# A change to a kernel

A Trainium2 kernel in raw Bass. Each change is traced through the code before it is run; then its result is given, and at the end why.

## The inputs

From the reference program:

~~~python
kernel_name = 'mk_gnn_resnorm_d4_gnn_r32_0b03c5'
~~~

The reference program's inputs, by name, type and shape:

~~~text
x: float32 [3125, 16]
src: int32 [100000]
dst: int32 [100000]
edge_attr_16: float32 [100000, 16]
edge_attr_2: float32 [100000, 2]
edge_attr_3: float32 [100000, 3]
edge_attr_48: float32 [100000, 48]
L1_gnn_fc0_w1: float32 [48, 48]
L1_gnn_fc0_b1: float32 [48]
L1_gnn_fc0_w2: float32 [48, 320]
L1_gnn_fc0_b2: float32 [320]
L1_gnn_fc1_w1: float32 [48, 48]
L1_gnn_fc1_b1: float32 [48]
L1_gnn_fc1_w2: float32 [48, 320]
L1_gnn_fc1_b2: float32 [320]
L1_gnn_bn0_gs: float32 [16]
L1_gnn_bn0_bs: float32 [16]
L1_gnn_bn0_gv: float32 [4]
L1_gnn_bn1_gs: float32 [16]
L1_gnn_bn1_bs: float32 [16]
L2_gnn_W_enet: float32 [2, 256]
L2_gnn_b_enet: float32 [256]
L2_gnn_W_root: float32 [16, 16]
L2_gnn_bias: float32 [16]
L2_gnn_gamma: float32 [16]
L2_gnn_beta: float32 [16]
L3_gnn_W1: float32 [16, 16]
L3_gnn_b1: float32 [16]
L3_gnn_W2: float32 [16, 16]
L3_gnn_b2: float32 [16]
~~~

## The kernel

This version passes the check below. Parts that the changes do not touch are left out, as marked.

~~~python
from contextlib import ExitStack
import concourse.bass as bass
from concourse import mybir
ALU = mybir.AluOpType
ACT = mybir.ActivationFunctionType
AX = mybir.AxisListType
F32 = mybir.dt.float32
BF16 = mybir.dt.bfloat16
F16 = mybir.dt.float16
I32 = mybir.dt.int32
F32R = mybir.dt.float32r
RMAX = bass.bass_isa.ReduceOp.max
P = 128
N = 3125
E = 100000
D = 16
NB = -(-N // P)
NP_ = NB * P
T = 8
SUP = T * P
NSUP = 98
EP = NSUP * SUP
PAIRS = NSUP // 2
EK = 48
NV = 4
MJ = D + NV
MF = D + 3 * NV
EPS = 1e-5
DUMP = NP_ - 1
NC = 5
NH = NB // NC
CW = NC * P
AT = 7
WPAIR = [[6, 6], [2, 6]]
EH = 64
GP = 3
OA = 5
PT = T - GP
MID = NP_ // 2
R = 4
ROUNDS = NSUP // R
MP = [2 * (MF + 1), 2 * D]
QUADS = PAIRS // 2
GW = NH * 3 * D
AW = NH * D
ABANK = 512 // AW
EW = 6 * D
EBANK = 512 // EW
BIAS = NB - 1
assert PAIRS % 2 == 1 and NSUP % 2 == 0 and NSUP % R == 2 and EP >= E and NP_ > N
def repeat(ap, axis, n):
    wide = ap.unsqueeze(axis)
    shape = list(wide.shape)
    shape[axis] = n
    return wide.broadcast_to(shape)
def build(nc, a):
    with ExitStack() as ctx:
        def sb(name, shape, dt=F32):
            return ctx.enter_context(nc.sbuf_tensor(name, shape, dt))
        def sem(name):
            return ctx.enter_context(nc.semaphore(name))
        with nc.sbuf_tensor("big", [P, 2, T, NH * MP[0]], F32R) as big, nc.sbuf_tensor("oh5", [P, 2, T, CW], F32R) as oh5:
            pass
        oht = sb("oht", [P, 2, NC, SUP], BF16)
        mk = sb("mk", [P, 2, T, GW], BF16)
        mkf = mk[:, :, :, :].rearrange("p b t n -> p b (t n)").bitcast(F32)[:, :, 0:T * AW]\
            .rearrange("p b (t n) -> p b t n", t=T)
        rest = sb("rest", [P, 2 * T * (NH * MP[0] + CW) - NC * SUP - T * GW])
        iota_h = rest[:, 0:NP_ // 2].bitcast(F16)
        REST0 = NP_ // 2 + R * SUP // 2
        VW = R * 2 * T * (3 * D + 2) // 2
# ... lines 72 to 83 left out
        src_h = sb("src_h", [P, NSUP, T])
# ... lines 85 to 93 left out
        iota_f = sb("iota_f", [P, NP_])
# ... lines 95 to 115 left out
        oh_h = sb("oh_h", [P, 2, T, NH])
# ... lines 117 to 121 left out
        vb = eat[:, :, 0:SUP // 2].bitcast(F16)
        pid_c = sb("pid_c", [P, NC])
# ... lines 124 to 164 left out
        ps = ctx.enter_context(nc.psum_tensor("ps", [P, 8, 512], F32))
        psf = ps[:, :, :].rearrange("p b n -> p (b n)")
        TBANK = [0, 1, 2, 3, 4, 6, 7]
# ... lines 168 to 214 left out
        g_in = {p: [sem(f"g_in{p}_{b}") for b in range(2 if p < 3 else R)] for p in (2, 3, 4)}
# ... lines 216 to 220 left out
        gm_done = {p: sem(f"gm_done{p}") for p in (2, 3, 4)}
        mk_done = {p: sem(f"mk_done{p}") for p in (2, 3, 4)}
# ... lines 223 to 241 left out
        tabs = [nc.dram_tensor(f"table{p}", (NP_, w), F32, kind="Internal").ap()
                for p, w in enumerate([D, MF, D, 3 * D // 2, 3 * D // 2])]
        tabw = [D, MF, D, 3 * D // 2, 3 * D // 2]
        vtab = nc.dram_tensor("vtab", (NSUP, SUP), F16, kind="Internal").ap()
# ... lines 246 to 256 left out
        def load_window(eng, s, table=None):
            word = eng.value_load((win if table is None else table)[0:1, bass.ds(s, 1)], min_val=0, max_val=(1 << 23) - 1)
            lo = eng.snap(word & 31, min_val=0, max_val=NB - 1)
            hi = eng.snap((word >> 5) & 31, min_val=1, max_val=NB)
            off = eng.snap(word >> 10, min_val=0, max_val=4096)
            return lo, hi, off
        @block.sync
        def _(sp):
# ... lines 265 to 279 left out
            for i, n in enumerate(["gs0", "bs0", "gv0", "gs1", "bs1", "bias", "gamma", "beta", "gb1"]):
                k = a[n].shape[0]
                sp.dma_start(par[:, i, 0:k], a[n].rearrange("(o k) -> o k", o=1).broadcast_to([P, k])).then_inc(s_par, 16)
            sp.dma_start(c2[:, :], a["gb2"].rearrange("(o k) -> o k", o=1).broadcast_to([P, D])).then_inc(s_par, 16)
            def store_table(p):
                sp.wait_ge(s_tabr, p + 1)
                rows = tab[:, :, 0:tabw[p]] if p < 3 else tabbf
                sp.dma_start(tabs[p].rearrange("(q p) f -> p q f", p=P), rows).then_inc(s_tab, 16)
            def load_idx(p, b, s):
                sp.dma_start(idx[:, b, :], gidxv[p][bass.ds(s, 1), :, :].rearrange("o p t -> p (o t)")).then_inc(idx_in[p][b], 16)
            def load_eat(l, b, s):
                sp.dma_start(eat[0:2 * EK, b, 0:SUP // 2], a["eat"][bass.ds(s, 1), :, :].rearrange("o k n -> k (o n)")).then_inc(eat_in[l][b], 16)
            for p in range(2):
                for b in range(2):
# ... lines 294 to 301 left out
                if p == 1:
                    sp.wait_ge(s_rowv, 1)
                    sp.dma_start(vtab, row_v).then_inc(s_vtab, 16)
                with sp.Fori(1, PAIRS) as i:
                    for b in range(2):
# ... lines 307 to 311 left out
            def load_vb(p, k, s):
                sp.dma_start(vb[:, k, :], vtab[bass.ds(s, 1), :].broadcast_to([P, SUP])).then_inc(vb_in[p][k], 16)
            def refill(p, i, k):
                sp.wait_ge(g_in[p][k], i * 16 * T)
                load_idx(p, k, i * 4 + 2 * k)
                sp.wait_ge(oht_done[p], (i * 2 + k - 1) * NC)
                load_vb(p, k, i * 4 + 2 * k + 1)
            sp.wait_ge(h_mm[1], NSUP)
            for k in range(2):
                load_vb(2, k, 2 * k + 1)
                for h in range(2):
                    sp.wait_ge(gl_in[1][k][h], PAIRS * 16 * (T // 2))
                load_idx(2, k, 2 * k)
            store_table(2)
            with sp.Fori(1, QUADS) as i:
                for k in range(2):
                    refill(2, i, k)
            refill(2, QUADS, 0)
            def load_tail(p, b, s):
                sp.dma_start(vb[:, b, 0:PT * P], vtab[bass.ds(s, 1), GP * P:SUP].broadcast_to([P, PT * P]))\
                    .then_inc(vb_in[p][b], 16)
            for p in (3, 4):
                sp.wait_ge(oht_done[p - 1], (PAIRS if p == 3 else NSUP) * NC)
                for b in range(2):
                    load_tail(p, b, b)
                for r in range(R):
                    if p == 3 and r < 2:
                        sp.wait_ge(g_in[2][r], (QUADS + 1 - r) * 16 * T)
                    elif p == 4:
                        sp.wait_ge(g_in[3][r], (ROUNDS + (1 if r < 2 else 0)) * 16 * GP)
                    load_idx(p, r, r)
                store_table(p)
                def refill_ring(i, r, more):
                    s = i * R + r
                    if more:
                        sp.wait_ge(g_in[p][r], (i + 1) * 16 * GP)
                        load_idx(p, r, s + R)
                    sp.wait_ge(oht_done[p], s * NC + NC)
                    load_tail(p, r % 2, s + 2)
                with sp.Fori(0, ROUNDS - 1) as i:
                    for r in range(R):
                        refill_ring(i, r, True)
                for r in range(R):
                    refill_ring(ROUNDS - 1, r, r < 2)
            sp.wait_ge(s_fin, 1)
            full = N // P
            sp.dma_start(a["out"][0:full * P, :].rearrange("(q p) f -> p q f", p=P), x[:, 0:full, :]).then_inc(s_out, 16)
            sp.dma_start(a["out"][full * P:N, :], x[0:N - full * P, full, :]).then_inc(s_out, 16)
            sp.wait_ge(s_out, 32)
            sp.wait_ge(s_tab, 16 * 5)
        @block.gpsimd
        def _(pool):
            nc.gpsimd.iota(iota_i[:, :], [[1, NP_]], base=0, channel_multiplier=0).then_inc(s_iota, 1)
            nc.gpsimd.iota(pid_i[:, :], [[0, 1]], base=0, channel_multiplier=1).then_inc(s_iota, 1)
# ... lines 366 to 369 left out
            def rest_of(j, r):
                pool.wait_ge(ea_hi, j + 1)
                nc.gpsimd.tensor_tensor(ea16[:, r, :, :, :], ea16[:, r, :, :, :], vals[:, r, :, :, 0:D],
                                        ALU.subtract).then_inc(ea_rest, 1)
            def low_part(j, r):
                pool.wait_ge(ea_mid, j + 1)
                nc.gpsimd.tensor_tensor(vals[:, r, :, :, 2 * D + 1:3 * D + 1], ea16[:, r, :, :, :],
                                        vals[:, r, :, :, D + 1:2 * D + 1], ALU.subtract).then_inc(ea_lo, 1)
            rest_of(0, 0)
            with pool.Fori(0, PAIRS // R) as i:
                for r in range(R):
                    rest_of(i * R + (r + 1), (r + 1) % R)
                    low_part(i * R + r, r)
            low_part(PAIRS - 1, 0)
            def gather(p, b, seen):
                pool.sem_inc(s_step, 1)
                pool.wait_ge(idx_in[p][b], seen * 16)
                pool.sem_inc(s_step, 1)
                for t in range(T if p == 2 else GP):
                    nc.gpsimd.indirect_dma_start(
                        out=(gb if p == 2 else gr)[:, b, t, 0:tabw[p]], out_offset=None, in_=tabs[p],
                        in_offset=bass.IndirectOffsetOnAxis(ap=idx[:, b, t:t + 1], axis=0)).then_inc(g_in[p][b], 16)
            def gather_half(p, b, seen, h):
                pool.sem_inc(s_step, 1)
                if h == 0:
                    pool.wait_ge(idx_in[p][b], seen * 16)
                    pool.sem_inc(s_step, 1)
                for t in range(h * (T // 2), (h + 1) * (T // 2)):
                    nc.gpsimd.indirect_dma_start(
                        out=gb[:, b, t, 0:tabw[p]], out_offset=None, in_=tabs[p],
                        in_offset=bass.IndirectOffsetOnAxis(ap=idx[:, b, t:t + 1], axis=0)).then_inc(gl_in[p][b][h], 16)
            for p in range(2):
                pool.wait_ge(s_tab, 16 * (p + 1))
                for b in range(2):
                    for h in range(2):
                        gather_half(p, b, 1, h)
                with pool.Fori(1, PAIRS) as i:
# ... lines 407 to 410 left out
            def gather_pair(i, k):
                pool.wait_ge(vp_done, (i * 2 + k) * 6 + 1)
                gather(2, k, i + 1)
# ... lines 414 to 420 left out
                def gather_ring(i, r):
                    pool.wait_ge(sc_done[p], i * R + r + 1)
                    gather(p, r, i + 1)
# ... lines 424 to 429 left out
        def _(act):
            taken = [0]
            def root(out, in_):
                act.wait_ge(s_sqi, taken[0] + 1)
                nc.scalar.activation(out, in_, ACT.Sqrt).then_inc(s_sqo, 1)
                taken[0] += 1
            def node_root():
                root(r1_root[:, :], r1[:, :])
            def stat_root():
                root(sv_root[:, :], sv[:, 0:D])
            def load_pair(i, r):
                act.wait_ge(ea_lo, i * R + r + 1)
                act.sem_inc(s_turn, 1)
                for b in range(2):
                    nc.scalar.dma_start(ea16[:, r, b, :, :].rearrange("p t f -> p (t f)"),
                                        e16[bass.ds(i * 2 * R + 2 * r + b, 1), :, :].rearrange("o p f -> p (o f)")).then_inc(ea_in[r], 16)
            def high_part(j, r, seen):
                act.wait_ge(ea_in[r], seen * 32)
                act.wait_ge(row_used[0], j + 1)
                nc.scalar.activation(vals[:, r, :, :, 0:D], ea16[:, r, :, :, :], ACT.Copy).then_inc(ea_hi, 1)
            def mid_part(j, r):
                act.wait_ge(ea_rest, j + 1)
                nc.scalar.activation(vals[:, r, :, :, D + 1:2 * D + 1], ea16[:, r, :, :, :], ACT.Copy).then_inc(ea_mid, 1)
# ... lines 453 to 475 left out
            for l in range(2):
                def hidden(s, b):
                    act.wait_ge(h_mm[l], s + 1)
                    nc.scalar.activation(ht[0:EH + EK + 1, b, 0:SUP // 2], ps[0:EH + EK + 1, 5, :], ACT.Relu,
                                         bias=b1[l][0:EH + EK + 1, 0:1]).then_inc(h_act[l], 1)
                def source_onehots(s, b, h):
                    t0, t1 = 4 * h, min(4 * h + 4, AT)
                    for t in range(t0, t1):
                        nc.scalar.activation(oh5[:, b, t, :], iota_f[:, 0:CW], ACT.Abs,
                                             bias=src_n[:, bass.ds(s, 1), t]).then_inc(a_abs[l], 1)
                    act.wait_ge(a_abs[l], s * AT + t1)
                    nc.scalar.activation(oh5[:, b, t0:t1, :], oh5[:, b, t0:t1, :].bitcast(F32),
                                         ACT.Relu, bias=ones[:, 0:1], scale=-1.0).then_inc(a_done[l], 1)
                def step(s, b, first, last):
                    if not first:
                        act.wait_ge(sc_mm[l], s * T - 4)
                    source_onehots(s, b, 0)
                    if not last:
                        if not (first and b == 0):
                            act.wait_ge(w_mm[l], s * 4)
                        hidden(s + 1, 1 - b)
                    if not first:
                        act.wait_ge(sc_mm[l], s * T)
                    source_onehots(s, b, 1)
# ... lines 500 to 523 left out
            for p in (3, 4):
                def window_onehots(i, r):
                    s = i * R + r
                    lo, hi, off = load_window(act, s)
                    with act.Fori(lo, hi) as c:
                        c = nc.s_assert_within(c, 0, NB - 1, skip_runtime_bounds_check_because="a block index out of the window table")
                        turn = act.snap((off + c) & (R - 1), min_val=0, max_val=R - 1)
                        act.wait_ge(of_used[p], off + c + 1)
                        act.sem_inc(s_turn, 1)
                        for t in range(OA):
                            oh = oh_f[:, bass.ds(turn, 1), t, :].rearrange("p o n -> p (o n)")
                            nc.scalar.activation(oh, iota_h[:, bass.ds(c * P, P)], ACT.Abs,
                                                 bias=dst_f[:, bass.ds(s, 1), t], scale=-1.0).then_inc(of_abs[p], 1)
                        act.wait_ge(of_abs[p], (off + c) * OA + OA)
                        act.sem_inc(s_turn, 1)
                        oh = oh_f[:, bass.ds(turn, 1), 0:OA, :].rearrange("p o t n -> p (o t n)")
                        nc.scalar.activation(oh, oh, ACT.Relu, bias=ones[:, 0:1], scale=-1.0).then_inc(of_ready[p], 1)
# ... lines 541 to 553 left out
        def _(pe):
            def zero_bank(bk):
                return nc.tensor.matmul(ps[:, bk, :], zeros[:, 0:P], zeros[:, :], start=True, stop=False, skip_group_check=True)
            def pair_windows(w, j, rhs_of, out_of):
                lo, hi, off = load_window(pe, j, win2)
                with pe.Fori(lo, hi) as c:
                    c = nc.s_assert_within(c, 0, NB - 1, skip_runtime_bounds_check_because="a block index out of the window table")
                    out = out_of(c)
                    for h in range(2):
                        pe.wait_ge(oh_ready[w][h], off + c + 1)
                        for t in range(T):
                            mm = nc.tensor.matmul(out, oh_r[:, h, t, :], rhs_of(h, t),
                                                  start=False, stop=False, skip_group_check=True)
                        mm.then_inc(oh_used[w][h], 1)
            def partition_sum(k):
                pe.wait_ge(s_str, k + 1)
                nc.tensor.matmul(ps[:, 5, 0:32], ones[:, :], stat[:, :], start=True, stop=True,
                                 skip_group_check=True).then_inc(s_sts, 1)
            def node_product(k, rows, n, wts):
                F = P // n
# ... lines 574 to 576 left out
                def group_products(j):
                    pe.wait_ge(s_nmc, nm_banks[k] + j + 1)
                    for u in range(4 * j, min(4 * j + 4, groups)):
                        m = min(n, NB - u * n)
                        mm = nc.tensor.matmul(ps[:, 5, 64 + u * n * D:64 + (u * n + m) * D], xt[0:m * F, u, :],
                                              wts[0:m * F, 0:m * D], start=True, stop=True, skip_group_check=True)
                    return mm
# ... lines 584 to 601 left out
            def mean_step(j, r):
                lo, hi, off = load_window(pe, j, win2)
                pe.wait_ge(ea_lo, j + (R + 1))
                with pe.Fori(lo, hi) as c:
                    c = nc.s_assert_within(c, 0, NB - 1, skip_runtime_bounds_check_because="a block index out of the window table")
                    at = pe.snap(c * 64, min_val=0, max_val=(NB - 1) * 64)
                    for h in range(2):
                        pe.wait_ge(oh_ready[0][h], off + c + 1)
                        for t in range(T):
                            mm = nc.tensor.matmul(psf[:, bass.ds(at, 3 * D + 1)], oh_p[:, h, :, t],
                                                  vals[:, r, h, t, 0:3 * D + 1], start=False, stop=False, skip_group_check=True)
                        mm.then_inc(oh_used[0][h], 1)
                nc.tensor.matmul(ps[:, 6, 0:32], zeros[:, 0:P], zeros[:, 0:32], start=True, stop=True)\
                    .then_inc(row_used[0], 1)
# ... lines 616 to 618 left out
            mean_step(PAIRS - 1, 0)
            nc.tensor.matmul(ps[:, 6, 0:32], zeros[:, 0:P], zeros[:, 0:32], start=True, stop=True).then_inc(s_accd, 1)
            pe.wait_ge(s_par, 16 * 21)
            for l in range(2):
                W = NH * MP[l]
# ... lines 624 to 630 left out
                def scatter_tile(s, b, t):
                    if t % 4 == 0:
                        pe.wait_ge(o_done[l], s * 2 + (t // 4 + 1))
                        pe.wait_ge(a_done[l], s * 2 + (t // 4 + 1))
                    if t == AT:
                        pe.wait_ge(l_done[l], s * 2 + 2)
                    for c in range(NC):
                        out = ps[:, c, 0:W] if l == 0 else ps[:, c // 3, (c % 3) * W:(c % 3 + 1) * W]
                        mm = nc.tensor.matmul(out, oh5[:, b, t, c * P:(c + 1) * P], big[:, b, t, 0:W],
                                              start=False, stop=False, skip_group_check=True)
                    mm.then_inc(sc_mm[l], 1)
                def hidden(s, b, n):
                    pe.wait_ge(eat_in[l][b], n * 16)
                    nc.tensor.matmul(ps[:, 5, :], w1[l][:, :], eat[:, b, 0:SUP // 2],
                                     start=True, stop=True).then_inc(h_mm[l], 1)
                def weights(s, b, t, first):
                    if t == 0:
                        pe.wait_ge(h_act[l], s + 1)
                    back = 1 if l == 0 else 2
                    if t % 2 == 0 and not (first and b == 0 and t // 2 < back):
                        pe.wait_ge(p_done[l], s * 4 + (t // 2 + 1 - back))
                    c = t % 2
                    mm = nc.tensor.matmul(ps[:, WPAIR[l][t // 2 % 2] + c, 0:MJ * D],
                                          ht[:, b, (t // 2) * P:(t // 2 + 1) * P], w2[l][:, c, :], start=True, stop=True)
                    if t % 2 == 1:
                        mm.then_inc(w_mm[l], 1)
                def step(s, b, n, first, last):
                    for g in range(T // 2):
                        weights(s, b, 2 * g, first)
                        weights(s, b, 2 * g + 1, first)
                        for t in (2 * g, 2 * g + 1):
                            if t < 4 and not first:
                                scatter_tile(s - 2, b, t + 4)
                            if t >= 4 and not (first and b == 0):
                                scatter_tile(s - 1, 1 - b, t - 4)
                        if g == 2 and not last:
                            pe.wait_ge(h_act[l], s + 1)
                            hidden(s + 1, 1 - b, n + b)
# ... lines 669 to 678 left out
                for t in range(T):
                    scatter_tile(NSUP - 1, 1, t)
                nc.tensor.matmul(ps[:, 7, 0:32], zeros[:, 0:P], zeros[:, 0:32], start=True, stop=True).then_inc(s_accd, 1)
                if l == 0:
                    for k in range(3):
# ... lines 684 to 691 left out
            def gather_rows(j, k, g):
                if g == 0:
                    pe.wait_ge(oht_done[2], j * NC + NC)
                pe.wait_ge(mk_done[2], j * 2 + g + 2)
                for u in range(4):
                    e = (4 * g + u) * P
                    for c in range(NC):
                        for part in range(3):
                            mm = nc.tensor.matmul(ps[:, 5 + g, u * AW:(u + 1) * AW], oht[:, k, c, e:e + P],
                                                  tabk[:, c, part, :, :], start=(c + part == 0),
                                                  stop=(c == NC - 1 and part == 2), skip_group_check=True)
                mm.then_inc(gm_done[2], 1)
            def edge_step(j, i, k, ahead):
                if ahead:
                    gather_rows(j + 1, 1 - k, 0)
                    gather_rows(j + 1, 1 - k, 1)
                pe.wait_ge(vl_done, j * 2 + 4)
                pair_windows(1, j, lambda b, t: v96[:, b, t, :, :].rearrange("p k f -> p (k f)"),
                             lambda c: psf[:, bass.ds(pe.snap(c * EW + ((c * 52) >> 8) * (512 - EBANK * EW),
                                                              min_val=0, max_val=5 * 512 - EW), EW)])
                nc.tensor.matmul(ps[:, 7, 0:32], zeros[:, 0:P], zeros[:, 0:32], start=True, stop=True)\
                    .then_inc(row_used[1], 2)
            gather_rows(0, 0, 0)
# ... lines 715 to 718 left out
            edge_step(PAIRS - 1, QUADS, 0, False)
            nc.tensor.matmul(ps[:, 7, 0:32], zeros[:, 0:P], zeros[:, 0:32], start=True, stop=True).then_inc(s_accd, 1)
            node_product(0, lambda q, m: acc[:, q:q + m, :].rearrange("p q f -> p (q f)"), 2, wst)
            for k in range(5, 7):
                partition_sum(k)
            node_product(1, lambda q, m: x[:, q:q + m, :].rearrange("p q f -> p (q f)"), P // D, gw1)
            for p in (3, 4):
                for bk in range(5):
                    zero_bank(bk)
                pe.wait_ge(s_node, p + 1)
                pe.sem_inc(gm_done[p], 3)
                pe.sem_inc(sc_done[p], R)
                def sums_of(c):
                    at = pe.snap(c * AW + ((c * 43) >> 8) * (512 - ABANK * AW), min_val=0, max_val=5 * 512 - AW)
                    return at
                def gather_tiles(s, b):
                    pe.wait_ge(oht_done[p], s * NC + NC)
                    for g in range(3):
                        pe.wait_ge(mk_done[p], s * 3 + (g + 1))
                        for t in range(2 * g, min(2 * g + 2, PT)):
                            for c in range(NC):
                                mm = nc.tensor.matmul(ps[:, 5 + g, (t % 2) * GW:(t % 2 + 1) * GW],
                                                      oht[:, b, c, t * P:(t + 1) * P], tabc[:, c, :, :],
                                                      start=(c == 0), stop=(c == NC - 1), skip_group_check=True)
                        mm.then_inc(gm_done[p], 1)
                def idle_matmul():
                    return nc.tensor.matmul(ps[:, 4, 480:512], zeros[:, 0:P], zeros[:, 0:32], start=False, stop=False,
                                            skip_group_check=True)
                def scatter_tiles(at, ohs, r):
                    for t in range(T):
                        if t < GP:
                            mm = nc.tensor.matmul(psf[:, bass.ds(at, 3 * D)], ohs(t), gr[:, r, t, 0:3 * D // 2].bitcast(BF16),
                                                  start=False, stop=False, skip_group_check=True)
                        else:
                            for n in range(3):
                                mm = nc.tensor.matmul(psf[:, bass.ds(at, AW)], ohs(t), mk[:, r % 2, t - GP, n * AW:(n + 1) * AW],
                                                      start=False, stop=False, skip_group_check=True)
                    return mm
                def step(i, r, ahead):
                    s = i * R + r
                    if ahead:
                        gather_tiles(s + 1, 1 - r % 2)
                    lo, hi, off = load_window(pe, s)
                    pe.wait_ge(g_in[p][r], (i + 1) * 16 * GP)
                    pe.wait_ge(mk_done[p], s * 3 + 6)
                    with pe.Fori(lo, hi) as c:
                        c = nc.s_assert_within(c, 0, NB - 1, skip_runtime_bounds_check_because="a block index out of the window table")
                        turn = pe.snap((off + c) & (R - 1), min_val=0, max_val=R - 1)
                        pe.wait_ge(of_ready[p], off + c + 1)
                        pe.wait_ge(od_ready[p], off + c + 1)
                        scatter_tiles(sums_of(c), lambda t: oh_f[:, bass.ds(turn, 1), t, :].rearrange("p o n -> p (o n)"), r)                            .then_inc(of_used[p], 1)
                    idle_matmul().then_inc(sc_done[p], 1)
                gather_tiles(0, 0)
                with pe.Fori(0, ROUNDS) as i:
                    for r in range(R):
                        step(i, r, True)
                for r in range(2):
                    step(ROUNDS, r, r == 0)
                idle_matmul().then_inc(s_accd, 1)
                if p == 3:
                    node_product(2, lambda q, m: hh[:, q:q + m, :].rearrange("p q f -> p (q f)"), P // D, gw2)
        @block.vector
        def _(dve):
            V = nc.vector
            chain = [0]
            def link(ins):
                chain[0] += 1
                ins.then_inc(s_dve, 1)
                dve.wait_ge(s_dve, chain[0])
            def bc(ap, n):
                return repeat(ap, len(ap.shape), n)
            roots = [1]
            def square_root(v, root, tmp, k):
                dve.wait_ge(s_sqo, k)
                link(V.tensor_scalar(tmp, root, 1e-30, None, ALU.max))
                link(V.reciprocal(tmp, tmp))
                link(V.tensor_tensor(tmp, tmp, v, ALU.mult))
                link(V.tensor_tensor(root, root, tmp, ALU.add))
                link(V.tensor_scalar(root, root, 0.5, None, ALU.mult))
# ... lines 798 to 844 left out
            V.memset(sm[:, :], 0.0).then_inc(s_setup, 1)
            def one_sup(ap3, s):
                return ap3[:, bass.ds(s, 1), :].rearrange("p o t -> p (o t)")
            def pair_onehots(w, j):
                lo, hi, off = load_window(dve, j, win2)
                with dve.Fori(lo, hi) as c:
                    c = nc.s_assert_within(c, 0, NB - 1, skip_runtime_bounds_check_because="a block index out of the window table")
                    for h in range(2):
                        dve.wait_ge(oh_used[w][h], off + c + 1)
                        cols = repeat(iota_f[:, bass.ds(c * P, P)], 1, T)
                        V.tensor_tensor(oh_r[:, h, :, :], bc(one_sup(dst_f, j * 2 + h), P), cols,
                                        ALU.is_equal).then_inc(oh_ready[w][h], 1)
# ... lines 857 to 870 left out
            def layer_norm(xx):
                link(V.tensor_reduce(r1[:, :], xx, AX.X, ALU.add))
                link(V.tensor_scalar(r1[:, :], r1[:, :], 1.0 / D, None, ALU.mult))
                link(V.tensor_tensor(xx, xx, bc(r1[:, :], D), ALU.subtract))
                link(V.tensor_tensor(t2[:, :, 0:D], xx, xx, ALU.mult))
                link(V.tensor_reduce(r1[:, :], t2[:, :, 0:D], AX.X, ALU.add))
                roots[0] += 1
                V.tensor_scalar(r1[:, :], r1[:, :], 1.0 / D, EPS, ALU.mult, ALU.add).then_inc(s_sqi, 1)
                square_root(r1[:, :], r1_root[:, :], r1_t[:, :], roots[0])
                link(V.reciprocal(r1[:, :], r1_root[:, :]))
                link(V.tensor_tensor(xx, xx, bc(r1[:, :], D), ALU.mult))
            def table_parts(rows):
                link(V.tensor_copy(tabb[:, :, 0, :], rows))
                link(V.tensor_tensor(t2[:, :, 0:D], rows, tabb[:, :, 0, :], ALU.subtract))
                link(V.tensor_copy(tabb[:, :, 1, :], t2[:, :, 0:D]))
                link(V.tensor_tensor(t2[:, :, 0:D], t2[:, :, 0:D], tabb[:, :, 1, :], ALU.subtract))
                link(V.tensor_copy(tabb[:, :, 2, :], t2[:, :, 0:D]))
            stats = [0]
            def node_sum(src, n):
                V.tensor_reduce(stat[:, 0:n], src.rearrange("p q f -> p f q"), AX.X, ALU.add).then_inc(s_str, 1)
                stats[0] += 1
                dve.wait_ge(s_sts, stats[0])
            def over_nodes(ap, f):
                return repeat(ap, 1, NB)
# ... lines 895 to 947 left out
            for l in range(2):
                p = l
                W = MF if l == 0 else D
                L = W + 1 if l == 0 else W
                J_ = MJ if l == 0 else D
                m0 = NV if l == 0 else 0
                def products_of(s, b, g, first):
                    dve.wait_ge(w_mm[l], s * 4 + g + 1)
                    if g % 2 == 0 and not (first and b == 0):
                        dve.wait_ge(r_done[l], s * 2 + (g // 2 - 1))
                    xin = gb[:, b, 2 * g:2 * g + 2, 0:D] if l == 0 else gb[:, b, 2 * g:2 * g + 2, 12:32]
                    k = WPAIR[l][g % 2]
                    wv = ps[:, k:k + 2, 0:MJ * D].rearrange("p t (j i) -> p t j i", j=J_)
                    pv = prod[:, 2 * g:2 * g + 2, :].rearrange("p t (j i) -> p t j i", j=J_)
                    V.tensor_tensor(pv, wv, repeat(xin, 2, J_), ALU.mult).then_inc(p_done[l], 1)
                def reduce_half(s, b, h, first):
                    dve.wait_ge(p_done[l], s * 4 + 2 * h + 2)
                    if not first:
                        dve.wait_ge(m_lo[l], s * 2 + (h - 3))
                    pv = prod[:, 4 * h:4 * h + 4, :].rearrange("p t (j i) -> p t j i", j=J_)
                    V.tensor_reduce(msg[:, b, 4 * h:4 * h + 4, 0:J_], pv, AX.X, ALU.add).then_inc(r_done[l], 1)
                def vectors(s, b, h):
                    dve.wait_ge(r_done[l], s * 2 + h + 1)
                    rh = rhat[:, bass.ds(s, 1), 4 * h:4 * h + 4, :].rearrange("p o t c -> p (o t) c")
                    V.tensor_tensor(msg[:, b, 4 * h:4 * h + 4, MJ:MJ + 12].rearrange("p t (j c) -> p t j c", c=3),
                                    bc(msg[:, b, 4 * h:4 * h + 4, 0:NV], 3), repeat(rh, 2, NV),
                                    ALU.mult).then_inc(q_done[l], 1)
                def split_half(s, b, h, early):
                    if l == 0:
                        dve.wait_ge(q_done[l], s * 2 + h + 1)
                    else:
                        dve.wait_ge(r_done[l], s * 2 + h + 1)
                    if not early:
                        dve.wait_ge(o_done[l], s * 2 + (h - 3))
                    V.tensor_copy(parts[l][:, b, 4 * h:4 * h + 4, 0:W],
                                  msg[:, b, 4 * h:4 * h + 4, m0:m0 + W]).then_inc(m_hi[l], 1)
                def low_half(s, b, h):
                    dve.wait_ge(m_hi[l], s * 2 + h + 1)
                    V.tensor_tensor(parts[l][:, b, 4 * h:4 * h + 4, L:L + W], msg[:, b, 4 * h:4 * h + 4, m0:m0 + W],
                                    parts[l][:, b, 4 * h:4 * h + 4, 0:W].bitcast(F32), ALU.subtract).then_inc(m_lo[l], 1)
                def spread_half(s, b, h, early):
                    dve.wait_ge(l_done[l], s * 2 + 1)
                    dve.wait_ge(m_lo[l], s * 2 + h + 1)
                    if not early:
                        dve.wait_ge(sc_mm[l], s * T + (4 * h - 4))
                    V.tensor_tensor(big[:, b, 4 * h:4 * h + 4, 0:NH * MP[l]].rearrange("p t (h f) -> p t h f", h=NH),
                                    repeat(parts[l][:, b, 4 * h:4 * h + 4, :].bitcast(F32), 2, NH),
                                    bc(oh_h[:, b, 4 * h:4 * h + 4, :], MP[l]), ALU.mult).then_inc(o_done[l], 1)
                def step(s, b, n, first):
                    prior = not (first and b == 0)
                    dve.wait_ge(gl_in[p][b][0], n * 16 * (T // 2))
                    if l == 1:
                        dve.wait_ge(gl_in[p][b][1], n * 16 * (T // 2))
                        rh = rhat[:, bass.ds(s, 1), :, :].rearrange("p o t c -> p (o t) c")
                        V.tensor_tensor(vprod[:, :, :, :], gb[:, b, :, 0:12].rearrange("p t (j c) -> p t j c", c=3),
                                        repeat(rh, 2, NV), ALU.mult).then_inc(q_done[l], 1)
                        dve.wait_ge(q_done[l], s * 2 + 1)
                        V.tensor_reduce(gb[:, b, :, 28:32], vprod[:, :, :, :], AX.X, ALU.add).then_inc(q_done[l], 1)
                        dve.wait_ge(q_done[l], s * 2 + 2)
                    products_of(s, b, 0, first)
                    if prior:
                        split_half(s - 1, 1 - b, 1, first)
                        spread_half(s - 1, 1 - b, 0, first)
                    products_of(s, b, 1, first)
                    if prior:
                        low_half(s - 1, 1 - b, 1)
                    if not first:
                        dve.wait_ge(o_done[l], s * 2 - 2)
                    V.tensor_tensor(oh_h[:, b, :, :], bc(one_sup(src_h, s), NH), repeat(iota_f[:, 0:NH], 1, T),
                                    ALU.is_equal).then_inc(l_done[l], 1)
                    if not first:
                        dve.wait_ge(sc_mm[l], s * T)
                    V.tensor_scalar(oh5[:, b, AT, :], iota_f[:, 0:CW], src_v[:, bass.ds(s, 1), AT], None,
                                    ALU.is_equal).then_inc(l_done[l], 1)
                    reduce_half(s, b, 0, first)
                    dve.wait_ge(gl_in[p][b][1], n * 16 * (T // 2))
                    products_of(s, b, 2, first)
                    if l == 0:
                        vectors(s, b, 0)
                    if prior:
                        spread_half(s - 1, 1 - b, 1, first)
                    products_of(s, b, 3, first)
                    split_half(s, b, 0, first)
                    reduce_half(s, b, 1, first)
                    low_half(s, b, 0)
                    if l == 0:
                        vectors(s, b, 1)
# ... lines 1035 to 1094 left out
            def node_product(k, n, meanwhile):
                F = P // n
# ... lines 1097 to 1113 left out
            def scaled_table(res):
                link(V.tensor_tensor(tab[:, :, 0:D], res, bc(dinv[:, :], D), ALU.mult))
                table_parts(tab[:, :, 0:D])
                dve.sem_inc(s_tabr, 1)
            def source_onehots(j, i, k):
                s = i * 4 + 2 * k + 1
                dve.wait_ge(mk_done[2], j * 2 + 1)
                V.tensor_tensor(oh_h[:, k, :, :], bc(one_sup(src_h, s), NH), repeat(iota_f[:, 0:NH], 1, T),
                                ALU.is_equal).then_inc(hh_done[2], 1)
                dve.wait_ge(gm_done[2], j * 2 + 1)
                dve.wait_ge(vb_in[2][k], (i + 1) * 16)
                for c in range(NC):
                    V.tensor_scalar(oht[:, k, c, :], vb[:, k, :], pid_c[:, c:c + 1], None,
                                    ALU.is_equal).then_inc(oht_done[2], 1)
            def edge_network():
# ... lines 1129 to 1132 left out
                def edge_products(s, b, rows):
                    dve.wait_ge(vl_done, s + 1)
                    for k in range(2):
                        ek = ea2[:, bass.ds(s, 1), :, k].rearrange("p o t -> p (o t)")
                        V.tensor_tensor(v48[:, b, :, k * D:(k + 1) * D], rows, bc(ek, D), ALU.mult).then_inc(vp_done, 1)
                    V.tensor_copy(v48[:, b, :, 2 * D:3 * D], rows).then_inc(vp_done, 1)
                def low_parts(s, b):
                    dve.wait_ge(vp_done, s * 3 + 13)
                    dve.wait_ge(vh_done, s + 1)
                    V.tensor_tensor(v96[:, b, :, 1, :], v48[:, b, :, :], v96[:, b, :, 0, :].bitcast(F32),
                                    ALU.subtract).then_inc(vl_done, 1)
                def select_rows(j, k, g):
                    dve.wait_ge(gm_done[2], j * 2 + g + 4)
                    if g == 0:
                        dve.wait_ge(rd_done, j * 2 + 1)
                        dve.wait_ge(hh_done[2], j + 1)
                    V.tensor_tensor(mkf[:, k, 4 * g:4 * g + 4, :].rearrange("p t (h f) -> p t h f", h=NH),
                                    ps[:, 5 + g, 0:4 * AW].rearrange("p (t h f) -> p t h f", t=4, h=NH),
                                    bc(oh_h[:, k, 4 * g:4 * g + 4, :], D), ALU.mult).then_inc(mk_done[2], 1)
                    dve.wait_ge(mk_done[2], j * 2 + g + 4)
                    if g == 0:
                        dve.wait_ge(vp_done, j * 6 + 4)
                    V.tensor_reduce(gx[:, k, 4 * g:4 * g + 4, :],
                                    mkf[:, k, 4 * g:4 * g + 4, :].rearrange("p t (h f) -> p t f h", h=NH),
                                    AX.X, ALU.add).then_inc(rd_done, 1)
                def step(j, i, k, ahead):
                    s = i * 4 + 2 * k
                    if ahead:
                        source_onehots(j + 1, i + k, 1 - k)
                    dve.wait_ge(g_in[2][k], (i + 1) * 16 * T)
                    edge_products(s, 0, gb[:, k, :, 0:D])
                    select_rows(j, k, 0)
                    low_parts(s, 0)
                    select_rows(j, k, 1)
                    dve.wait_ge(rd_done, j * 2 + 5)
                    edge_products(s + 1, 1, gx[:, k, :, :])
                    low_parts(s + 1, 1)
                    pair_onehots(1, j)
                source_onehots(0, 0, 0)
                with dve.Fori(0, QUADS) as i:
                    for k in range(2):
                        step(i * 2 + k, i, k, True)
                step(PAIRS - 1, QUADS, 0, False)
            def tile_onehots(p, s, b, n, first):
                if not first:
                    dve.wait_ge(mk_done[p], s * 3)
                V.tensor_tensor(oh_h[:, b, 0:PT, :], bc(one_sup(src_h, s)[:, GP:T], NH), repeat(iota_f[:, 0:NH], 1, PT),
                                ALU.is_equal).then_inc(hh_done[p], 1)
                if not first:
                    dve.wait_ge(gm_done[p], s * 3)
                dve.wait_ge(vb_in[p][b], n * 16)
                for c in range(NC):
                    V.tensor_scalar(oht[:, b, c, 0:PT * P], vb[:, b, 0:PT * P], pid_c[:, c:c + 1], None,
                                    ALU.is_equal).then_inc(oht_done[p], 1)
            def convolution(p):
                dve.sem_inc(mk_done[p], 3)
                def select_rows(s, b):
                    dve.wait_ge(sc_done[p], s + 3)
                    dve.wait_ge(hh_done[p], s + 1)
                    for g in range(3):
                        n = min(2, PT - 2 * g)
                        dve.wait_ge(gm_done[p], s * 3 + (g + 4))
                        V.tensor_tensor(mk[:, b, 2 * g:2 * g + n, :].rearrange("p t (h n) -> p t h n", h=NH),
                                        ps[:, 5 + g, 0:n * GW].rearrange("p (t h n) -> p t h n", t=n, h=NH),
                                        bc(oh_h[:, b, 2 * g:2 * g + n, :], 3 * D), ALU.mult).then_inc(mk_done[p], 1)
                def window_onehots(s, bounds):
                    lo, hi, off = bounds
                    with dve.Fori(lo, hi) as c:
                        c = nc.s_assert_within(c, 0, NB - 1, skip_runtime_bounds_check_because="a block index out of the window table")
                        turn = dve.snap((off + c) & (R - 1), min_val=0, max_val=R - 1)
                        dve.wait_ge(of_used[p], off + c + 1)
                        oh = oh_f[:, bass.ds(turn, 1), OA:T, :].rearrange("p o t n -> p (o t) n")
                        V.tensor_tensor(oh, bc(one_sup(dst_f, s)[:, OA:T], P), repeat(iota_h[:, bass.ds(c * P, P)], 1, T - OA),
                                        ALU.is_equal).then_inc(od_ready[p], 1)
                def step(i, r, more):
                    s = i * R + r
                    if more:
                        tile_onehots(p, s + 2, r % 2, i * 2 + (r // 2 + 2), False)
                    if more or r == 0:
                        bounds = load_window(dve, s + 1)
                        select_rows(s + 1, 1 - r % 2)
                        window_onehots(s + 1, bounds)
                dve.sem_inc(od_ready[p], BIAS)
                tile_onehots(p, 1, 1, 1, True)
                select_rows(0, 0)
                window_onehots(0, load_window(dve, 0))
                with dve.Fori(0, ROUNDS) as i:
                    for r in range(R):
                        step(i, r, True)
                for r in range(2):
                    step(ROUNDS, r, False)
            for p in range(2, 5):
                if p == 2:
# ... lines 1226 to 1238 left out
                    def shift_nodes():
                        link(V.tensor_scalar(iota_h[:, :], iota_f[:, :], -float(MID), None, ALU.add))
                        link(V.tensor_scalar(dst_f[:, :, :], dst_f[:, :, :], -float(MID), None, ALU.add))
                        dve.sem_inc(s_shift, 1)
# ... lines 1243 to 1256 left out
                else:
# ... lines 1258 to 1264 left out
                    V.tensor_tensor(t1[:, :, 0:D], t2[:, :, 0:D],
                                    over_nodes(par[:, C1, :] if p == 3 else c2[:, :], D), ALU.add).then_inc(s_thi, 1)
                    dve.wait_ge(s_th, p - 2)
                    if p == 3:
# ... lines 1269 to 1277 left out
def kernel(**inputs):
# ... lines 1279 to 1283 left out
    def pad_rows(v, n, fill=0):
        out = np.full((n,) + v.shape[1:], fill, v.dtype)
        out[:v.shape[0]] = v
        return out
# ... lines 1288 to 1316 left out
    def diagonal(w, n):
        k, f = w.shape
        out = np.zeros((n * k, n * f), w.dtype)
        for i in range(n):
            out[i * k:(i + 1) * k, i * f:(i + 1) * f] = w
        return out
# ... lines 1323 to 1332 left out
    for name, v in arrays.items():
        v = np.ascontiguousarray(v)
        feeds[f"in_{name}"] = v
        aps[name] = nc.dram_tensor(f"in_{name}", v.shape, mb.dt.from_np(v.dtype), kind="ExternalInput").ap()
    aps["out"] = nc.dram_tensor("out_x", (N, D), mb.dt.float32, kind="ExternalOutput").ap()
# ... lines 1338 to 1341 left out
~~~

## The check

Each version is built for the chip and then run in the instruction-level simulator with its race detector on. The run must end, and the outputs must be finite and agree with the reference within bounds. A version can fail by a data race, a semaphore race, a deadlock, NaN or inf, wrong values, a read of memory that it has not written, or a refusal by the build. The simulator fills memory that was never written with NaN and refuses most reads of bytes that still belong to an earlier tile.

## Change 1, to the kernel above

~~~diff
--- before.py
+++ after.py
@@ -33,9 +33,12 @@
 AT = 7
 WPAIR = [[6, 6], [2, 6]]
 EH = 64
-GP = 3
+GPS = (3, 4)
+GP = min(GPS)
 OA = 5
 PT = T - GP
+TAIL = [T - n for n in GPS]
+GROUPS = [[2, 2, n - 4] for n in TAIL]
 MID = NP_ // 2
 R = 4
 ROUNDS = NSUP // R
@@ -328,7 +331,8 @@
                     refill(2, i, k)
             refill(2, QUADS, 0)
             def load_tail(p, b, s):
-                sp.dma_start(vb[:, b, 0:PT * P], vtab[bass.ds(s, 1), GP * P:SUP].broadcast_to([P, PT * P]))\
+                n = TAIL[b]
+                sp.dma_start(vb[:, b, 0:n * P], vtab[bass.ds(s, 1), SUP - n * P:SUP].broadcast_to([P, n * P]))\
                     .then_inc(vb_in[p][b], 16)
             for p in (3, 4):
                 sp.wait_ge(oht_done[p - 1], (PAIRS if p == 3 else NSUP) * NC)
@@ -338,13 +342,13 @@
                     if p == 3 and r < 2:
                         sp.wait_ge(g_in[2][r], (QUADS + 1 - r) * 16 * T)
                     elif p == 4:
-                        sp.wait_ge(g_in[3][r], (ROUNDS + (1 if r < 2 else 0)) * 16 * GP)
+                        sp.wait_ge(g_in[3][r], (ROUNDS + (1 if r < 2 else 0)) * 16 * GPS[r % 2])
                     load_idx(p, r, r)
                 store_table(p)
                 def refill_ring(i, r, more):
                     s = i * R + r
                     if more:
-                        sp.wait_ge(g_in[p][r], (i + 1) * 16 * GP)
+                        sp.wait_ge(g_in[p][r], (i + 1) * 16 * GPS[r % 2])
                         load_idx(p, r, s + R)
                     sp.wait_ge(oht_done[p], s * NC + NC)
                     load_tail(p, r % 2, s + 2)
@@ -385,7 +389,7 @@
                 pool.sem_inc(s_step, 1)
                 pool.wait_ge(idx_in[p][b], seen * 16)
                 pool.sem_inc(s_step, 1)
-                for t in range(T if p == 2 else GP):
+                for t in range(T if p == 2 else GPS[b % 2]):
                     nc.gpsimd.indirect_dma_start(
                         out=(gb if p == 2 else gr)[:, b, t, 0:tabw[p]], out_offset=None, in_=tabs[p],
                         in_offset=bass.IndirectOffsetOnAxis(ap=idx[:, b, t:t + 1], axis=0)).then_inc(g_in[p][b], 16)
@@ -734,8 +738,11 @@
                 def gather_tiles(s, b):
                     pe.wait_ge(oht_done[p], s * NC + NC)
                     for g in range(3):
+                        if GROUPS[b][g] == 0:
+                            pe.sem_inc(gm_done[p], 1)
+                            continue
                         pe.wait_ge(mk_done[p], s * 3 + (g + 1))
-                        for t in range(2 * g, min(2 * g + 2, PT)):
+                        for t in range(2 * g, 2 * g + GROUPS[b][g]):
                             for c in range(NC):
                                 mm = nc.tensor.matmul(ps[:, 5 + g, (t % 2) * GW:(t % 2 + 1) * GW],
                                                       oht[:, b, c, t * P:(t + 1) * P], tabc[:, c, :, :],
@@ -746,12 +753,12 @@
                                             skip_group_check=True)
                 def scatter_tiles(at, ohs, r):
                     for t in range(T):
-                        if t < GP:
+                        if t < GPS[r % 2]:
                             mm = nc.tensor.matmul(psf[:, bass.ds(at, 3 * D)], ohs(t), gr[:, r, t, 0:3 * D // 2].bitcast(BF16),
                                                   start=False, stop=False, skip_group_check=True)
                         else:
                             for n in range(3):
-                                mm = nc.tensor.matmul(psf[:, bass.ds(at, AW)], ohs(t), mk[:, r % 2, t - GP, n * AW:(n + 1) * AW],
+                                mm = nc.tensor.matmul(psf[:, bass.ds(at, AW)], ohs(t), mk[:, r % 2, t - GPS[r % 2], n * AW:(n + 1) * AW],
                                                       start=False, stop=False, skip_group_check=True)
                     return mm
                 def step(i, r, ahead):
@@ -759,7 +766,7 @@
                     if ahead:
                         gather_tiles(s + 1, 1 - r % 2)
                     lo, hi, off = load_window(pe, s)
-                    pe.wait_ge(g_in[p][r], (i + 1) * 16 * GP)
+                    pe.wait_ge(g_in[p][r], (i + 1) * 16 * GPS[r % 2])
                     pe.wait_ge(mk_done[p], s * 3 + 6)
                     with pe.Fori(lo, hi) as c:
                         c = nc.s_assert_within(c, 0, NB - 1, skip_runtime_bounds_check_because="a block index out of the window table")
@@ -1176,13 +1183,14 @@
             def tile_onehots(p, s, b, n, first):
                 if not first:
                     dve.wait_ge(mk_done[p], s * 3)
-                V.tensor_tensor(oh_h[:, b, 0:PT, :], bc(one_sup(src_h, s)[:, GP:T], NH), repeat(iota_f[:, 0:NH], 1, PT),
+                m = TAIL[b]
+                V.tensor_tensor(oh_h[:, b, 0:m, :], bc(one_sup(src_h, s)[:, T - m:T], NH), repeat(iota_f[:, 0:NH], 1, m),
                                 ALU.is_equal).then_inc(hh_done[p], 1)
                 if not first:
                     dve.wait_ge(gm_done[p], s * 3)
                 dve.wait_ge(vb_in[p][b], n * 16)
                 for c in range(NC):
-                    V.tensor_scalar(oht[:, b, c, 0:PT * P], vb[:, b, 0:PT * P], pid_c[:, c:c + 1], None,
+                    V.tensor_scalar(oht[:, b, c, 0:m * P], vb[:, b, 0:m * P], pid_c[:, c:c + 1], None,
                                     ALU.is_equal).then_inc(oht_done[p], 1)
             def convolution(p):
                 dve.sem_inc(mk_done[p], 3)
@@ -1190,7 +1198,10 @@
                     dve.wait_ge(sc_done[p], s + 3)
                     dve.wait_ge(hh_done[p], s + 1)
                     for g in range(3):
-                        n = min(2, PT - 2 * g)
+                        n = GROUPS[b][g]
+                        if n == 0:
+                            dve.sem_inc(mk_done[p], 1)
+                            continue
                         dve.wait_ge(gm_done[p], s * 3 + (g + 4))
                         V.tensor_tensor(mk[:, b, 2 * g:2 * g + n, :].rearrange("p t (h n) -> p t h n", h=NH),
                                         ps[:, 5 + g, 0:n * GW].rearrange("p (t h n) -> p t h n", t=n, h=NH),
~~~

### Trace

1. The diff, in order.
   - Constants: `GPS = (3, 4)`, `GP` stays 3, `PT` stays 5, `TAIL = [5, 4]`, `GROUPS = [[2, 2, 1], [2, 2, 0]]`.
   - `load_tail`: bytes of `vb[:, b]` and the `vtab` offset.
   - SP waits on `g_in[3]` and `g_in[p][r]`: counts by `GPS[r % 2]`.
   - `gather`: trip count, `gr[:, b, t]`, `g_in`.
   - `gather_tiles` (PE): for an empty group, `pe.sem_inc(gm_done[p], 1)` and no matmul; banks 5 to 7.
   - `scatter_tiles`: split index, `gr` and `mk` indices. PE `step`: `g_in` count.
   - `tile_onehots` (DVE): widths in `oh_h`, `oht`, `vb`.
   - `select_rows` (DVE): for an empty group, `dve.sem_inc(mk_done[p], 1)` and no read.

2. Parity. R = 4 and `s = i * R + r`, so `s % 2 == r % 2`. These callers pass that parity as `b`: `load_tail(p, r % 2, s + 2)`, `tile_onehots(p, s + 2, r % 2, ...)`, `gather_tiles(s + 1, 1 - r % 2)`, `select_rows(s + 1, 1 - r % 2)`. For s = 0, 1, 50 and 97 the slots are 0, 1, 0, 1. Writers and readers agree.

3. Tile positions, slot 1. `load_tail` takes columns 512 to 1023 of the row, tiles 4 to 7, into `vb` columns 0 to 511. `one_sup(src_h, s)[:, T - m:T]` is also tiles 4 to 7. The scatter uses `gr` for t = 0 to 3 and `mk[:, 1, t - 4]` for t = 4 to 7. Those four `mk` tiles are written by groups 0 and 1. Slot 0 gives tiles 3 to 7, as before. A group of two tiles takes 2 * 240 = 480 fp32 columns, within one 512-column bank. The values line up, and the stale fifth tile of slot 1 is not read.

4. Gather counts. For ring slot r, `gather` adds 16 * 3 or 16 * 4 to `g_in[p][r]`; `step` and `refill_ring` wait for `(i + 1)` times that. At the end of p = 3, ROUNDS = 24, slots 0 and 1 have 25 gathers: 1200 and 1600. SP's p = 4 wait asks exactly `25 * 16 * GPS[r % 2]`; slots 2 and 3 ask 1152 and 1536. These agree. The new access `gr[:, r, 3, 0:24]` on odd r depends on the declaration of `gr`, which is left out; its extent is not judged.

5. Totals of the two counters. `gm_done` starts with 3 and gets three increments per step in either parity; so does `mk_done`. No wait starves: for s = 97 the PE wait is `mk_done >= 297`, and DVE supplies 3 + 98 * 3 = 297. The `sem_inc` needs no partner first, so no cycle appears.

6. Is `pe.sem_inc(gm_done[p], 1)` ordered behind the matmuls whose completion `gm_done` counts? In the passing code all three increments of a step sit on matmuls (`mm.then_inc(gm_done[p], 1)`), and matmuls complete in program order. So a value names a particular group. The new increment is not attached to a matmul. The Trainium skill's PSUM page states that semaphore operations are run by the sequencer, which waits only for earlier instructions to be dispatched, not for completion; an increment placed behind a matmul can land while it is in flight.

7. First trip by hand, p = 3, s = 0, PE calling `gather_tiles(1, 1)`.
   - After super 0, `gm_done` = 3 + 3 = 6.
   - g = 0: wait `mk_done >= 4`, ten matmuls (2 tiles, NC = 5) into bank 5, the last increments.
   - g = 1: wait `mk_done >= 5`, ten matmuls into bank 6, the last increments.
   - g = 2: `sem_inc` at once, with no wait before it.
   The DVE runs `select_rows(1, 1)`: g = 0 waits for `gm_done >= 7`, g = 1 for `gm_done >= 8`.
   The TensorE queue is 64 deep, so ten bank-6 matmuls can be dispatched and unfinished when the `sem_inc` lands. If only group 0 has finished, the count is 6 + 1 + 1 = 8, and the g = 1 wait passes with bank 6 still being written. If group 0 is also in flight, the `sem_inc` alone makes 7. Two different increments can meet the same wait.

8. Does another line hold DVE back? Before that read DVE waits on `sc_done[p] >= s + 3` = 4, already met by `pe.sem_inc(sc_done[p], R)`, and on `hh_done[p] >= 2`, its own counter. `tile_onehots(p, 2, 0, ...)` runs first and asks `gm_done >= 6`, which covers super 0 only. Those five `oht` writes may make the wait late in time, but they give no order with the bank-6 matmuls. The question stays open: nothing printed closes it.

9. The mirror on DVE. `dve.sem_inc(mk_done[p], 1)` follows the group-1 `tensor_tensor` of super 1, with no wait on that instruction. `mk_done` is 6 before super 1. PE's `gather_tiles(2, 0)` waits for 7 at g = 0 and 8 at g = 1 before overwriting banks 5 and 6. Group 0 plus the early increment make 8 while group 1 may still read bank 6. Before that, PE's step 1 has not yet reached `pe.wait_ge(mk_done[p], s * 3 + 6)`, since `gather_tiles(s + 1, ...)` comes first in `step`. So this too is unordered. The wait `s * 3 + 6` = 9 itself is sound: it needs all three increments, in whatever order.

10. Older sem_incs compared. `pe.sem_inc(gm_done[p], 3)` stands before any matmul that counts on that semaphore, so no wait can mix it with later ones. `dve.sem_inc(s_tabr, 1)` follows `link`, which waits for completion. The loop end uses `idle_matmul().then_inc(sc_done[p], 1)`, a matmul, where a bare increment would have been dispatched early. The two new ones lack such a carrier. The skipped `mk_done` wait for bank 7 loses nothing: no matmul touches bank 7 there, and the next even super waits for `s * 3 + 3`.

11. Weighing. Indices, widths and totals close. Two faults remain, both recurring at every odd super. The first met is `gm_done`: a bare increment not ordered with the matmul increments, so the waits for 7 and 8 can be met by different ones. Its consequence is a DVE read of bank 6 during a PE write, and the `mk_done` twin gives the reverse. The detector is likely to name the semaphore first, with a data race on PSUM as the second choice. A pass would need `sem_inc` to be held until earlier engine work completes. The forecast is a semaphore race on `gm_done` or `mk_done`.

Verdict before the run: it fails with a semaphore race (chance of passing: 14 in 100).

### Result

The version failed with a semaphore race.

~~~text
SemaphoreRace: PE (I-5002) increments semaphore 205:gm_done3 from 8 to 9 and is not ordered after DVE (I-8444)'s wait for it >= 6, which can be met by PE (I-4959) (incremented it to 6) and also by this update: on hardware the wait may pass after either.
~~~

## Trying a fix

Step 6 found it: I-5002 is the bare `pe.sem_inc(gm_done[p], 1)`, 8 to 9; I-4959 is super 0's last group, reaching 6, so the fault also reaches the wait for 6. The third count, and step 9's `mk_done` twin, must ride on the last real group's instruction.

~~~diff
--- before.py
+++ after.py
@@ -40,4 +40,5 @@
 TAIL = [T - n for n in GPS]
 GROUPS = [[2, 2, n - 4] for n in TAIL]
+COUNTS = [[1, 1, 1] if n > 4 else [1, 2, 0] for n in TAIL]
 MID = NP_ // 2
 R = 4
@@ -740,5 +741,4 @@
                     for g in range(3):
                         if GROUPS[b][g] == 0:
-                            pe.sem_inc(gm_done[p], 1)
                             continue
                         pe.wait_ge(mk_done[p], s * 3 + (g + 1))
@@ -748,5 +748,5 @@
                                                       oht[:, b, c, t * P:(t + 1) * P], tabc[:, c, :, :],
                                                       start=(c == 0), stop=(c == NC - 1), skip_group_check=True)
-                        mm.then_inc(gm_done[p], 1)
+                        mm.then_inc(gm_done[p], COUNTS[b][g])
                 def idle_matmul():
                     return nc.tensor.matmul(ps[:, 4, 480:512], zeros[:, 0:P], zeros[:, 0:32], start=False, stop=False,
@@ -1201,10 +1201,9 @@
                         n = GROUPS[b][g]
                         if n == 0:
-                            dve.sem_inc(mk_done[p], 1)
                             continue
                         dve.wait_ge(gm_done[p], s * 3 + (g + 4))
                         V.tensor_tensor(mk[:, b, 2 * g:2 * g + n, :].rearrange("p t (h n) -> p t h n", h=NH),
                                         ps[:, 5 + g, 0:n * GW].rearrange("p (t h n) -> p t h n", t=n, h=NH),
-                                        bc(oh_h[:, b, 2 * g:2 * g + n, :], 3 * D), ALU.mult).then_inc(mk_done[p], 1)
+                                        bc(oh_h[:, b, 2 * g:2 * g + n, :], 3 * D), ALU.mult).then_inc(mk_done[p], COUNTS[b][g])
                 def window_onehots(s, bounds):
                     lo, hi, off = bounds
~~~

Each odd super now moves both counters by 1 and then by 2 (6, 7, 9 for super 1), and every increment rides on completed work. Waits for 8 and 9 are both met by group 1, after its bank-6 access; totals stay at 297. `row_used[1]` already takes an increment of 2. The remaining risk is a fault hidden so far, such as the fourth `gr` tile on odd slots overlapping storage whose declaration is left out. Chance of passing: 84 in 100.

The patched version passed the check.

The run confirms that both counters close without bare per-step increments, and that `gr[:, r, 3, 0:24]` raised no fault; the patched version was not run on a chip. The patch cures the fault and gives up neither an overlap nor a part of the change. "must ride on the last real group's instruction" is too strict: an `idle_matmul()` could carry PE's count. The `mk_done` hunk was not tested alone.

## Why change 1 failed

For a wait for at least a count, an increment that the wait did not count is safe when it is ordered after the wait or after the increments that the wait counted. Before the change, the third increment of a step sat on a matmul, behind `pe.wait_ge(mk_done[p], s * 3 + (g + 1))`. The new increment is bare, so it is not ordered after the matmul I-4959, whose increment DVE's wait counts. The `continue` also skips the `mk_done` wait, for 6 at s = 1, so the increment is not ordered after DVE's wait either. On hardware the values could be wrong too: DVE may read a bank still being written, though that timing is not run.

The trace in hindsight. The forecast was right. Step 6 decided it: an increment behind a matmul "can land while it is in flight". Step 7 tested the waits for 7 and 8; the message names the wait for 6, same increment.

Step 8 is false where it says that the wait for 6 "covers super 0 only". The bare increment can meet it, so it does not even secure super 0.

Step 10 is false for the reported pair where it says that the skipped wait "loses nothing". It asked for `mk_done` of 6, which DVE reaches only behind its g = 2 wait for `gm_done` of 6 in `select_rows(0, 0)`. The message does not say whether I-8444 is that wait or the later one in `tile_onehots(p, 2, 0, ...)`. The skipped wait would have put the increment after the first, and after I-4959, which the second counts, so either pair would have been ordered. The waits for 7 and 8 would have stayed open. The step is right that no matmul overwrites bank 7 there, but the read behind that g = 2 wait is of bank 7.

The result settles the `gm_done` doubt. The `mk_done` twin was not reported; the patched version removes it as well. Step 4 left `gr`'s extent open; the patched version passes with it.

To carry over. When an empty group's semaphore increment replaces one carried by a matmul, check every wait on that semaphore, earlier ones included, for whether the bare increment could meet it before the matmul does; then order the increment after those waits, or after the increments that they count (by a wait or an explicit drain before it), or let it ride on an instruction that completes after the counted work, such as the last real matmul or a later one.
